# A change to a kernel

A Trainium2 kernel in raw Bass. Each change is traced through the code before it is run; then its result is given, and at the end why.

## The inputs

From the reference program:

~~~python
kernel_name = 'mk_gnn_preln_d4_gnn_r8_6a350a'
~~~

The reference program's inputs, by name, type and shape:

~~~text
x: float32 [6250, 128]
src: int32 [100000]
dst: int32 [100000]
L0_gnn_W1: float32 [3, 128, 128]
L0_gnn_b1: float32 [3, 128]
L0_gnn_W2: float32 [3, 128, 128]
L0_gnn_b2: float32 [3, 128]
L0_gnn_g: float32 [3, 2, 128]
L0_gnn_be: float32 [3, 2, 128]
L0_gnn_rm: float32 [3, 2, 128]
L0_gnn_rv: float32 [3, 2, 128]
L1_gnn_W_msg: float32 [128, 128]
L1_gnn_b_msg: float32 [128]
L1_gnn_W_att: float32 [256, 1]
L1_gnn_b_att: float32 [1]
L1_gnn_W_ih: float32 [384, 128]
L1_gnn_b_ih: float32 [384]
L1_gnn_W_hh: float32 [384, 128]
L1_gnn_b_hh: float32 [384]
L1_gnn_gamma: float32 [128]
L1_gnn_beta: float32 [128]
L2_gnn_enc_w1: float32 [128, 128]
L2_gnn_enc_b1: float32 [128]
L2_gnn_enc_w2: float32 [128, 128]
L2_gnn_enc_b2: float32 [128]
L2_gnn_conv_w: float32 [5, 128, 128]
L2_gnn_gru_wih: float32 [384, 128]
L2_gnn_gru_whh: float32 [384, 128]
L2_gnn_gru_bih: float32 [384]
L2_gnn_gru_bhh: float32 [384]
L2_gnn_dec_w1: float32 [128, 128]
L2_gnn_dec_b1: float32 [128]
L2_gnn_dec_w2: float32 [128, 128]
L2_gnn_dec_b2: float32 [128]
L3_gnn_W: float32 [128, 128]
L3_gnn_b: float32 [128]
~~~

## The kernel

This version passes the check below. Parts that the changes do not touch are left out, as marked.

~~~python
from collections import defaultdict
from contextlib import ExitStack, contextmanager
from dataclasses import dataclass
import numpy as np
import concourse.bass as bass
from concourse import mybir
F32 = mybir.dt.float32
BF16 = mybir.dt.bfloat16
U8 = mybir.dt.uint8
U16 = mybir.dt.uint16
I16 = mybir.dt.int16
F16 = mybir.dt.float16
# ... lines 13 to 19 left out
D = 128
P = 128
NB = -(-N // P)
NP = NB * P
# ... lines 24 to 28 left out
SLOTS = 7
# ... lines 30 to 32 left out
PARTS = [(0, 4), (4, 3)]
PAIR = 2 * P
NCHUNK = (NB + 1) // 2
# ... lines 36 to 38 left out
HALF_BYTES = 13 * PAIR
# ... lines 40 to 44 left out
MOST_BANKS = 7
# ... lines 46 to 54 left out
WIDE_SLOTS = 3
CUT_SLOTS = 3
HEAD = 6
TAKE_AT = 1
# ... lines 59 to 64 stand in the diff
    return half * HALF_COLS[0] - LEAD[half]
KEY_BASE = 0x20000000
PAD_KEY = 0x28000000
MAGIC = float(3 << 22)
EDGE_P, EDGE_L = 125, 800
LOG_FREE = 10
# ... lines 71 to 74 left out
TILE = 256
# ... lines 76 to 109 left out
def scratch(nc, ctx, name, shape, dt=F32):
    return ctx.enter_context(nc.sbuf_tensor(f"{name}_{nc.next_id()}", shape, dt))
class Count:
    def __init__(self, engine, sem):
        self.engine, self.sem, self.n = engine, sem, 0
    def up(self):
        self.n += 1
        return 1
class Sorter:
    def __init__(self, ch):
        self.ch, self.e = ch, ch.engine
# ... lines 121 to 124 left out
    def stage(self, source, target, bit, c0=0, c1=FREE):
# ... lines 126 to 128 left out
    def turn(self, source, target, bit, c0=0, c1=FREE, falls=True):
# ... lines 130 to 132 left out
        for n in range(2 if falls else 1):
            (a, b), (lo, hi) = runs(source, n), runs(target, n)
            turned, kept = (b, a) if n == 0 else (a, b)
# ... lines 136 to 139 left out
def sort_edges(nc, net, src, dst, many, hot, loads):
    ps = net.ps
    matrices, vectors, directs, x = loads
# ... lines 143 to 147 left out
    with ExitStack() as tmp, stage(nc, *names) as (block, s):
        def sb(name, shape, dt=F32):
            return scratch(nc, tmp, name, shape, dt)
# ... lines 151 to 156 left out
        A = [sb(f"lines{b}", [P, FREE]) for b in (0, 1)]
        B = [sb(f"columns{b}", [P, FREE]) for b in (0, 1)]
# ... lines 159 to 186 left out
        def _(e):
# ... lines 188 to 221 left out
            at = 0
# ... lines 223 to 425 left out
    ps = net.ps
# ... lines 427 to 481 left out
    ps = net.ps
# ... lines 483 to 486 left out
        def sb(name, shape, dt):
            return scratch(nc, ctx, name, shape, dt)
# ... lines 489 to 674 left out
        def sb(name, shape, dt):
            return scratch(nc, ctx, name, shape, dt)
# ... lines 677 to 688 left out
class Net:
    def __init__(self, nc, ctx):
        self.nc, self.ctx = nc, ctx
        sb = self.sb
        self.hT = sb("hT", [P, NP])
        self.xN = sb("xN", [P, NP])
        self.ident = sb("ident", [P, P])
        self.zero = sb("zero", [P, 512], BF16)
        self.eps = sb("eps", [P, 1])
        self.root_power = sb("root_power", [P, 2])
        self.ps = ctx.enter_context(nc.psum_tensor("ps", [P, 8, 512], F32))
    def use_counts(self, ctx, count, more):
        self.count, self.more = count, more
        self.aggT = scratch(self.nc, ctx, "aggT", [P, NP])
        self.hN = scratch(self.nc, ctx, "hN", [P, 2 * NP])
        self.ring = scratch(self.nc, ctx, "ring", [P, SLOTS, HALF_BYTES], U8)
    def sb(self, name, shape, dt=F32):
        return self.ctx.enter_context(self.nc.sbuf_tensor(name, shape, dt))
# ... lines 707 to 720 left out
    def rsqrt(ch, y, var, root, t):
        e = ch.engine
        e.reciprocal(y, root).then_inc(ch.sem, ch.up()); e.wait_ge(ch.sem, ch.n)
        e.tensor_tensor(t, y, y, ALU.mult).then_inc(ch.sem, ch.up()); e.wait_ge(ch.sem, ch.n)
        e.scalar_tensor_tensor(t, var, LN_EPS, t, ALU.add, ALU.mult).then_inc(ch.sem, ch.up()); e.wait_ge(ch.sem, ch.n)
        e.tensor_scalar(t, t, -0.5, 1.5, ALU.mult, ALU.add).then_inc(ch.sem, ch.up()); e.wait_ge(ch.sem, ch.n)
        e.tensor_tensor(y, y, t, ALU.mult).then_inc(ch.sem, ch.up()); e.wait_ge(ch.sem, ch.n)
    def norm(self, add, before=None):
        nc, ps = self.nc, self.ps
# ... lines 730 to 793 left out
                e.sem_inc(s["stats"])
# ... lines 795 to 834 left out
        nc, ps = self.nc, self.ps
# ... lines 836 to 883 left out
        table, row = self.count_rows(plane)
# ... lines 885 to 901 left out
        nc, ps = self.nc, self.ps
        turns = NB // SLOTS
        first = plane == 0
# ... lines 905 to 921 left out
            def run(e, body, begin=lambda half: None, end=lambda half: None):
                begin(0)
                loops = turns - 1 if first else turns
                with e.Fori(0, loops) as kk:
                    body(kk, kk, first, 0)
                if first:
                    body(turns - 1, turns - 1, False, 0)
                end(0)
                begin(1)
                with e.Fori(0, turns) as kk:
                    body(kk + turns, kk, False, 1)
                end(1)
# ... lines 934 to 1093 left out
    def dense(self, source, layers, target, first_relu=False):
        nc, ps = self.nc, self.ps
        L = len(layers)
# ... lines 1097 to 1139 left out
        nc, ps = self.nc, self.ps
# ... lines 1141 to 1207 left out
        nc, ps = self.nc, self.ps
# ... lines 1209 to 1226 left out
    def attend(self, msg, scores, source_scores, gate_room, plane=0):
        nc, ps = self.nc, self.ps
# ... lines 1229 to 1233 left out
        with ExitStack() as tmp, stage(nc, *names, credited=credited) as (block, s):
# ... lines 1235 to 1251 left out
            def _(e):
                e.wait_ge(cleared, 1)
                for half in (0, 1):
                    with e.Fori(0, turns) as kk:
                        for j in range(SLOTS):
                            n = kk * SLOTS + (half * NB + j)
                            for c, (w0, size) in enumerate(MM_CHUNKS[half]):
# ... lines 1259 to 1261 left out
                                e.activation(gate[:, w0:w0 + size], scores[:, o:o + size], ACT.Sigmoid,
                                             bias=source_scores[:, bass.ds(kk * SLOTS + j, 1)])\
# ... lines 1264 to 1317 left out
    def batch_norm(self, gamma, beta):
# ... lines 1319 to 1323 left out
        with ExitStack() as tmp, stage(nc, "passed", "dve", "stats", "root", "inv", "done") as (block, s):
            def sb(n, shape):
                return scratch(nc, tmp, n, shape)
            stats, mv = sb("bn_st", [P, parts, 6]), sb("bn_mv", [P, 2])
            root, inv, t, scale, shift = (sb(f"bn_{n}", [P, 1]) for n in ("root", "inv", "t", "scale", "shift"))
# ... lines 1329 to 1337 left out
                e.sem_inc(s["stats"])
# ... lines 1339 to 1343 left out
                e.sem_inc(s["inv"])
            @block.scalar
            def _(e):
# ... lines 1347 to 1349 left out
                with e.Fori(0, NSLAB) as i:
                    e.activation(self.hT[:, bass.ds(i * SLAB, SLAB)], self.hT[:, bass.ds(i * SLAB, SLAB)], ACT.Identity,
                                 scale=scale[:, 0:1], bias=shift[:, 0:1]).then_inc(s["done"], 1)
                e.wait_ge(s["done"], NSLAB)
    def finish(self, out):
        nc, ps = self.nc, self.ps
        with ExitStack() as tmp, stage(nc, "passed", "store", *pairs("cut"), credited=pairs("turned", "added")) as (block, s):
            part = self.pieces(tmp)
            def cols(i, u):
# ... lines 1359 to 1417 left out
@dataclass(frozen=True)
class Enter:
    gru: object
    gamma: object
# ... lines 1422 to 1427 stand in the diff
@dataclass(frozen=True)
class Chunk:
    first: int
    blocks: int
# ... lines 1432 to 1441 left out
    def cols(self):
        return slice(self.first * P, (self.first + self.blocks) * P)
    @property
    def size(self):
        return self.blocks * P
class Flow:
# ... lines 1448 to 1454 stand in the diff
        self.need = [[0] * NB for _ in layers]
        made = 0
        ahead = HEAD if enter is None else HEAD + ENTER["source"]
        for q in range(3):
            for b, n in self.chunk_blocks(q):
                made += 1
                at = b - ahead - (enter is not None and b == 0)
                self.head.append(Chunk(b, n, -1, -1, at, -made, 0, 0, at + ahead - HEAD, made, 0))
        if enter is not None:
            ahead += 2 * len(self.head) + LAG + WIDE_SLOTS
            for j, c in enumerate(self.head):
                self.chunks.append(Chunk(c.first, c.blocks, -2, -1, 2 * j - ahead, j + 1, j % 2, int(j > 0), 0, 0, 0))
        self.before = len(self.chunks)
        for n in range(len(layers)):
            for q in range(3):
# ... lines 1470 to 1476 stand in the diff
                                             at + LAG, made, late))
        self.starting, self.turning = defaultdict(list), defaultdict(list)
        for c in self.chunks:
            self.starting[c.at].append(c)
        for c in self.head + self.chunks[self.before:]:
            if c.layer + 1 < len(layers):
                if c.layer < 0 or self.kinds[c.layer] != "decode":
                    self.turning[c.product].append(c)
                    self.products = c.made
# ... lines 1486 to 1494 stand in the diff
        return self.enter.gru if c.layer < 0 else self.layers[c.layer]
    def gated_due(self, g):
        return [c for c in self.starting[g] if c.layer < 0 or self.kinds[c.layer] in ("gru", "decode")]
# ... lines 1498 to 1507 left out
    def taken(self, third, upto):
        done = [sum(len(self.takes(t)[i]) for t in range(third)) for i in (0, 1)]
        return [done[i] + sum(c < upto for c in self.takes(third)[i]) for i in (0, 1)]
    def run(self):
        net, nc, ps = self.net, self.net.nc, self.net.ps
# ... lines 1513 to 1518 stand in the diff
            "high", "hi", "lo", "wide_act", "wide_dve", "used", "summed", "took_dve", "took_act", "product", "kept",
# ... lines 1520 to 1534 stand in the diff
                bn_stats = net.hN[:, NP:NP + 6 * NB].rearrange("p (k n) -> p k n", n=6)
                inv, off, root = ([scratch(nc, tmp, f"{m}{u}", [P, 2]) for u in (0, 1)] for m in ("inv", "off", "root"))
            rows = net.ring[:, :, :].rearrange("p j f -> p (j f)")[:, 0:ROW_SLOTS * ROW_BYTES].rearrange("p (j f) -> p j f", f=ROW_BYTES)
            def source(layer, k, n=1):
# ... lines 1539 to 1544 left out
            def along(row, n):
                return row.rearrange("p (a f) -> p a f", a=1).to_broadcast([P, n, P])
# ... lines 1547 to 1551 left out
            def _(e):
# ... lines 1553 to 1555 left out
                def store(e, q):
                    blocks = self.chunk_blocks(q)
                    groups = [blocks[i:i + 1] for i in range(len(blocks))] if q == 2 else [blocks]
                    at = sum(len(self.chunk_blocks(j)) for j in range(q))
# ... lines 1560 to 1587 left out
            def _(e):
                ch = Count(e, s["pool"])
                def inverse_root(y, t, m, var):
                    e.tensor_scalar(t, var, LN_EPS, None, ALU.add).then_inc(ch.sem, ch.up()); e.wait_ge(ch.sem, ch.n)
                    e.tensor_tensor(y, t, net.root_power[:, 0:y.shape[1]], ALU.pow).then_inc(ch.sem, ch.up()); e.wait_ge(ch.sem, ch.n)
                    e.tensor_tensor(t, y, y, ALU.mult).then_inc(ch.sem, ch.up())
# ... lines 1594 to 1600 stand in the diff
                        e.tensor_tensor(bn[:, 2:3], bn[:, 2:3], bn[:, 3:4], ALU.mult).then_inc(ch.sem, ch.up()); e.wait_ge(ch.sem, ch.n)
                        e.tensor_tensor(bn[:, 5:6], bn[:, 2:3], self.enter.gamma, ALU.mult).then_inc(ch.sem, ch.up()); e.wait_ge(ch.sem, ch.n)
                        e.tensor_tensor(bn[:, 6:7], bn[:, 0:1], bn[:, 5:6], ALU.mult).then_inc(ch.sem, ch.up()); e.wait_ge(ch.sem, ch.n)
                        e.tensor_tensor(bn[:, 7:8], self.enter.beta, bn[:, 6:7], ALU.subtract).then_inc(s["factors"], 1)
                    for c in self.entering_at(g - ENTER["root"]):
                        u = c.made % 2
                        y, t, m = inv[u][:, 0:c.blocks], root[u][:, 0:c.blocks], off[u][:, 0:c.blocks]
                        e.wait_ge(s["seen"], 2 * c.made - 1)
                        if c.made > 2:
# ... lines 1610 to 1616 stand in the diff
                    if g >= CUT_SLOTS:
                        e.wait_ge(s["used"], g - CUT_SLOTS + 1)
                    e.tensor_tensor(lo[:, g % CUT_SLOTS, :], source(n, k), high[:, g % CUT_SLOTS, :].bitcast(F32), ALU.subtract)\
                        .then_inc(s["lo"], 1)
                    for c in self.due(g - CHAIN["scaled"], "decode"):
# ... lines 1622 to 1628 stand in the diff
                        e.tensor_tensor(y, y, t, ALU.mult).then_inc(ch.sem, ch.up()); e.wait_ge(ch.sem, ch.n)
                        e.tensor_tensor(m, mean, y, ALU.mult).then_inc(ch.sem, ch.up()); e.wait_ge(ch.sem, ch.n)
                        e.tensor_scalar(m, m, -1.0, None, ALU.mult).then_inc(s["scaled"], 1)
                    for c in self.due(g - CHAIN["bias"], "decode"):
                        e.wait_ge(s["kept"], c.made)
# ... lines 1634 to 1636 left out
            def _(e):
                for g in self.steps:
                    if 0 <= g < total:
# ... lines 1640 to 1643 left out
                        early = True
                        for c, (w0, size) in enumerate(SUMS[q]):
                            if early and w0 + size > BY_ACT[q]:
                                e.wait_ge(s["wide_dve"], g + 1)
                                early = False
# ... lines 1649 to 1680 left out
                    for c in self.entering_at(g - ENTER["coded"]):
# ... lines 1682 to 1684 left out
                        if c.made > 2:
                            e.wait_ge(s["entered"], c.made - 2)
                        e.matmul(ps[:, 6, 0:c.size], self.enter.dense[0][0], room[2][c.made % 2][:, 0:c.size], start=True, stop=True)\
                            .then_inc(s["coded"], 1)
                    for c in self.entering_at(g - ENTER["encoded"]):
                        e.wait_ge(s["code"], min(c.made + 1, len(self.head)))
                        if c.made > 1:
# ... lines 1692 to 1698 stand in the diff
                            if act:
                                e.wait_ge(s["took_act"], act)
                        bank = 0 if c.lane else 5
                        if c.layer >= 0 and self.kinds[c.layer] == "out":
                            if c.late > 1 + c.apart:
                                e.wait_ge(s["done"], c.late - 1 - c.apart)
# ... lines 1705 to 1710 left out
                        elif gated:
                            gru = self.step(c)
# ... lines 1713 to 1721 left out
                                .then_inc(s["gates"], 1)
                        else:
                            if c.turn > 1 + c.apart:
                                e.wait_ge(s["mid" if L > 1 else "next"], c.turn - 1 - c.apart)
# ... lines 1726 to 1731 stand in the diff
                        e.matmul(ps[:, 1 if c.lane else 6, 0:c.size], layers[c.layer][1][0], room[0][c.turn % 2][:, 0:c.size],
                                 start=True, stop=True).then_inc(s["second"], 1)
                    for c in self.due(g - CHAIN["hidden"], "decode"):
                        e.wait_ge(s["next"], c.turn)
                        e.wait_ge(s["kept"], self.products)
# ... lines 1737 to 1778 left out
            def _(e):
                for g in self.steps:
                    if 0 <= g < total:
# ... lines 1782 to 1786 left out
                        e.wait_ge(s[f"row{g % ROW_SLOTS}"], g // ROW_SLOTS * 16 + 16)
                        if g >= WIDE_SLOTS:
                            e.wait_ge(s["used"], g - WIDE_SLOTS + 1)
                        widen(e.copy, g, 0, BY_ACT[q]).then_inc(s["wide_act"], 1)
                    if g >= NB and g % NB == TAKE_AT and g // NB <= last_third:
                        take(e, g // NB - 1, self.takes(g // NB - 1)[1], "took_act")
# ... lines 1793 to 1799 stand in the diff
                            if c.turn > 2:
                                e.wait_ge(s["next"], c.turn - 2)
                            for i in (0, 1):
                                e.activation(room[i][u][:, 0:c.size], ps[:, bank, i * PAIR:i * PAIR + c.size], ACT.Sigmoid,
                                             bias=self.step(c).b_sum[i]).then_inc(s["rz"], 1)
                        else:
                            _, func, scale, bias = layers[c.layer][0]
                            e.wait_ge(s["first"], c.turn)
                            if L > 1 and c.turn > 2:
                                e.wait_ge(s["second"], c.turn - 2)
                            out = room[0][u][:, 0:c.size] if L > 1 else net.hT[:, c.cols]
                            e.activation(out, ps[:, bank, 0:c.size], func, scale=scale, bias=bias)\
# ... lines 1812 to 1818 stand in the diff
                            e.activation(room[2][u][:, 0:c.size], room[2][u][:, 0:c.size], ACT.Tanh, bias=self.step(c).b_in[2])\
                                .then_inc(s["new"], 1)
                        elif L > 1:
                            _, func, scale, bias = layers[c.layer][1]
                            e.wait_ge(s["second"], c.turn)
                            e.activation(net.hT[:, c.cols], ps[:, 1 if c.lane else 6, 0:c.size], func, scale=scale, bias=bias)\
                                .then_inc(s["next"], 1)
                    for c in self.entering_at(g - ENTER["normal"]):
# ... lines 1827 to 1829 left out
                        e.activation(room[0][c.made % 2][:, 0:c.size], net.hT[:, c.cols], ACT.Identity, scale=bn[:, 5:6],
                                     bias=bn[:, 7:8]).then_inc(s["normal"], 1)
# ... lines 1832 to 1836 left out
                    for c in self.entering_at(g - ENTER["code"]):
                        _, func, _, bias = self.enter.dense[0]
                        e.wait_ge(s["coded"], c.made)
                        if c.made > 2:
                            e.wait_ge(s["encoded"], c.made - 2)
                        e.activation(mid[c.made % 2][:, 0:c.size], ps[:, 6, 0:c.size], func, bias=bias).then_inc(s["code"], 1)
                    for c in self.entering_at(g - ENTER["entered"]):
# ... lines 1844 to 1849 stand in the diff
                            e.wait_ge(s["opened"], c.late - 2)
                        e.activation(mid[c.late % 2][:, 0:c.size], ps[:, SOURCE, 0:c.size], ACT.Relu,
                                     bias=layers[c.layer].after.first[1]).then_inc(s["relu"], 1)
                    for c in self.due(g - CHAIN["opened"], "decode"):
                        e.wait_ge(s["biased"], c.late)
                        e.activation(mid[c.late % 2][:, 0:c.size], mid[c.late % 2][:, 0:c.size], ACT.Sigmoid).then_inc(s["opened"], 1)
                    for c in self.due(g - CHAIN["kept"], "decode"):
                        u = c.late % 2
                        e.wait_ge(s["scaled"], c.late)
                        for b in range(c.blocks):
                            ins = e.activation(source(c.layer + 1, c.first + b), net.xN[:, (c.first + b) * P:(c.first + b + 1) * P],
                                               ACT.Relu, scale=inv[u][:, b:b + 1], bias=off[u][:, b:b + 1])
                        ins.then_inc(s["kept"], 1)
                    for c in self.turning[behind]:
                        if c.layer < 0 and self.enter is not None:
# ... lines 1865 to 1871 stand in the diff
                ch = Count(e, s["dve"])
                for g in self.steps:
                    if 0 <= g < total:
# ... lines 1875 to 1904 left out
                                e.tensor_tensor(h, h, new, ALU.add).then_inc(s["next"], 1)
# ... lines 1906 to 1913 left out
                                e.tensor_tensor(h, h, new, ALU.add).then_inc(s["next"], 1)
                            else:
                                e.tensor_tensor(h, h, new, ALU.add).then_inc(ch.sem, ch.up()); e.wait_ge(ch.sem, ch.n)
                                e.tensor_scalar(h, h, 0.0, None, ALU.max).then_inc(s["next"], 1)
# ... lines 1918 to 1939 left out
                            e.tensor_copy(source(0, c.first, c.blocks), ps[:, SOURCE, 0:c.size]).then_inc(s["kept"], 1)
# ... lines 1941 to 1945 left out
                    for c in self.due(g - CHAIN["scaled"], "decode"):
# ... lines 1947 to 1955 left out
                        for b in range(c.blocks):
                            e.bn_aggr(mv[u][:, b, :], stats[u][:, b, :]).then_inc(s["spread"], 1)
                    for c in self.due(g - WIDE_SLOTS, "out"):
                        x = net.xN[:, c.cols]
# ... lines 1960 to 1965 stand in the diff
                    e.wait_ge(s["done"], self.chunks[-1].late)
def program(nc, a, out):
    count = nc.dram_tensor("count", [NP, ROW], U8, kind="Internal").ap()
    more = nc.dram_tensor("more", [(PLANES - 1) * NP, ROW], U8, kind="Internal").ap()
    with ExitStack() as ctx:
        net = Net(nc, ctx)
        sb = net.sb
# ... lines 1973 to 1975 left out
        names, matrices = {}, []
        for key, blocks in (("1ih", gates(a["L1_gnn_W_ih"])), ("1hh", gates(a["L1_gnn_W_hh"])),
                            ("2e1", [a["L2_gnn_enc_w1"]]), ("2e2", [a["L2_gnn_enc_w2"]]),
                            ("2ih", gates(a["L2_gnn_gru_wih"])), ("2hh", gates(a["L2_gnn_gru_whh"])),
                            ("2d1", [a["L2_gnn_dec_w1"]]), ("2d2", [a["L2_gnn_dec_w2"]]), ("3", [a["L3_gnn_W"]])):
            names[key] = range(len(matrices), len(matrices) + len(blocks))
            matrices += blocks
        def column(v):
# ... lines 1984 to 1990 left out
        b_att = sb("b_att", [P, 1])
        b_msg = sb("b_msg", [P, D])
        w_msg = sb("w_msg", [P, D + 1])
        att_rep = sb("att_rep", [P, P])
# ... lines 1995 to 2003 left out
        directs = [(b_msg[:, :], a["L1_gnn_b_msg"].rearrange("(a f) -> a f", a=1).to_broadcast([P, D])),
                   (w_msg[:, 0:D], a["L1_gnn_W_msg"])]
        layers0, steps = 3, 5
        w12 = sb("w12", [P, layers0, 2, D])
# ... lines 2008 to 2013 stand in the diff
            vectors += [(by_layer(vec[:, 0, :])[:, :, n], v.rearrange("l f -> f l"))]
        for q, v in enumerate((a["L0_gnn_g"], a["L0_gnn_be"], a["L0_gnn_rm"], a["L0_gnn_rv"])):
# ... lines 2016 to 2025 stand in the diff
            e.tensor_tensor(bn[:, 1, :], bn[:, 1, :], vec[:, 1, :], ALU.mult).then_inc(ch.sem, ch.up()); e.wait_ge(ch.sem, ch.n)
            e.tensor_tensor(bn[:, 3, :], vec[:, 0, :], vec[:, 3, :], ALU.subtract).then_inc(ch.sem, ch.up()); e.wait_ge(ch.sem, ch.n)
            e.tensor_tensor(bn[:, 3, :], bn[:, 3, :], bn[:, 1, :], ALU.mult).then_inc(ch.sem, ch.up()); e.wait_ge(ch.sem, ch.n)
# ... lines 2029 to 2035 stand in the diff
                def _(e):
                    e.tensor_tensor(b1s[:, :], b1i[:, :], b1h[:, :], ALU.add).then_inc(s["one"], 1)
                    e.tensor_tensor(b2s[:, :], b2i[:, :], b2h[:, :], ALU.add).then_inc(s["one"], 1)
# ... lines 2039 to 2051 stand in the diff
        encoder = [(wt("2e1")[0], ACT.Relu, 1.0, e1[:, :]), (wt("2e2")[0], ACT.Identity, 1.0, e2[:, :])]
        def gated_layer():
            scores = net.hN[:, 0:NP]
            gate_room = net.hN[:, NP:NP + HALF_BYTES]
            net.norm(add=True)
            with nc.sbuf_tensor(f"msg_{nc.next_id()}", [P, NP], F32) as msg:
                net.messages(msg, w_msg[:, :], b_msg[:, :], b_att[:, 0:1], source_scores)
                net.target_scores(att_rep[:, :], scores)
                net.attend(msg, scores, source_scores, gate_room)
                if net.many_planes:
                    net.other_planes(lambda plane: net.attend(msg, scores, source_scores, gate_room, plane))
        def encode():
            net.gru(wt("1ih"), wt("1hh"), *gru_biases(b1i, b1h, b1s))
            net.batch_norm(gam[:, :], bet[:, :])
            net.norm(add=True)
            net.dense(net.hT, encoder, net.hT)
        def decode():
            net.dense(net.hT, [(wt("2d1")[0], ACT.Relu, 1.0, d1[:, :]), (wt("2d2")[0], ACT.Sigmoid, 1.0, d2[:, :])], net.hT,
# ... lines 2070 to 2081 stand in the diff
                 weights=[w_steps[:, n, :] for n in range(steps)],
                 enter=Enter(Gru(wt("1ih"), wt("1hh"), *gru_biases(b1i, b1h, b1s)), gam[:, :], bet[:, :], encoder)).run()
        flag = nc.values_load(many[0:1, 0:1], min_val=0, max_val=1)
        with nc.If(flag > 0):
# ... lines 2086 to 2116 left out
~~~

## The check

Each version is built for the chip and then run in the instruction-level simulator with its race detector on. The run must end, and the outputs must be finite and agree with the reference within bounds. A version can fail by a data race, a semaphore race, a deadlock, NaN or inf, wrong values, a read of memory that it has not written, or a refusal by the build. The simulator fills memory that was never written with NaN and refuses most reads of bytes that still belong to an earlier tile.

## Change 1, to the kernel above

~~~diff
--- before.py
+++ after.py
@@ -59,6 +59,8 @@
 LAG = 4
 CHAIN = {"hidden": 5, "decoded": 7, "relu": 8, "biased": 10, "opened": 11, "scaled": 12, "kept": 14, "bias": 17}
 STORE_AT = 15
+LEAVE = {"first": 0, "relu": 3, "second": 4, "shift": 7, "seen": 7, "root": 8, "even": 11, "turned": 12, "state": 15, "message": 16, "score": 18,
+         "sent": 19, "scored": 21}
 ENTER = {"normal": 0, "turned": 0, "added": 2, "root": 3, "even": 5, "back": 5, "plain": 7, "coded": 7, "code": 9, "encoded": 10, "entered": 12, "source": 12}
 EVERY = 4
 def first_column(half):
@@ -1422,6 +1424,15 @@
     beta: object
     dense: list
 @dataclass(frozen=True)
+class Leave:
+    first: tuple
+    second: tuple
+    message: tuple
+    target: object
+    target_scores: object
+    source_scores: object
+    messages: object
+@dataclass(frozen=True)
 class Out:
     weight: object
     out: object
@@ -1448,7 +1459,7 @@
     def __init__(self, net, layers, weights=None, add_self=False, enter=None):
         self.net, self.layers, self.weights, self.add_self, self.enter = net, layers, weights, add_self, enter
         self.gated = isinstance(layers[0], Gru)
-        self.kinds = ["dense" if isinstance(l, list) else "out" if isinstance(l, Out) else "decode" if l.after else "gru"
+        self.kinds = ["dense" if isinstance(l, list) else "leave" if isinstance(l, Leave) else "out" if isinstance(l, Out) else "decode" if l.after else "gru"
                       for l in layers]
         self.total = 3 * len(layers) * NB
         self.head, self.chunks = [], []
@@ -1470,7 +1481,8 @@
                 third = 3 * n + q
                 base, tail = (third + 1) * NB, third + 1 == 3 * len(layers)
                 for j, (b, nb) in enumerate(self.chunk_blocks(q)):
-                    at = base + (TAKE_AT + 1 + 2 * j if tail else 1 + EVERY * j)
+                    spaced = 2 if tail and self.kinds[n] != "leave" else EVERY
+                    at = base + (TAKE_AT + 1 if tail else 1) + spaced * j
                     made += n + 1 < len(layers)
                     late = 1 + sum(c.layer == n for c in self.chunks)
                     self.chunks.append(Chunk(b, nb, n, third, at, len(self.chunks) + 1, j % 2 if tail else 0, int(tail and j > 0),
@@ -1486,9 +1498,13 @@
                 for b in range(c.first, c.first + c.blocks):
                     self.need[c.layer + 1][b] = c.made
         self.entering = {c.at: c for c in self.head} if enter is not None else {}
-        self.steps = range(-ahead, self.chunks[-1].at + LAG + WIDE_SLOTS + 1)
+        self.steps = range(-ahead, self.chunks[-1].at + (LEAVE["scored"] if self.kinds[-1] == "leave" else LAG + WIDE_SLOTS) + 1)
     def due(self, g, kind):
         return [c for c in self.starting[g] if c.layer >= 0 and self.kinds[c.layer] == kind]
+    def leaves_before(self, g):
+        return sum(c.at < g for c in self.chunks if self.kinds[c.layer] == "leave")
+    def blocks_upto(self, c):
+        return sum(d.blocks for d in self.chunks if d.layer == c.layer and d.late <= c.late)
     def entering_at(self, g):
         return [self.entering[g]] if g in self.entering else []
     def step(self, c):
@@ -1513,6 +1529,8 @@
         total, gated, layers, add_self = self.total, self.gated, self.layers, self.add_self
         L = 0 if gated else len(layers[0])
         final = layers[-1].out if self.kinds[-1] == "out" else None
+        leaving = self.kinds[-1] == "leave"
+        dense = sum(self.kinds[c.layer] == "dense" for c in self.chunks)
         last_third = 3 * len(layers)
         SOURCE = 7
         names = [f"row{j}" for j in range(ROW_SLOTS)] + [
@@ -1520,15 +1538,16 @@
             "first", "second", "mid", "gates", "rz", "pre", "new", "next", "dve",
             "hidden", "relu", "decoded", "biased", "opened", "spread", "pool", "scaled", "biases", "last", "done", "store",
             "measured", "power", "factors", "normal", "turned", "added", "seen", "rooted", "even", "back", "plain",
-            "coded", "code", "encoded", "entered"]
+            "coded", "code", "encoded", "entered", *[f"lv_{n}" for n in LEAVE if leaving]]
         with ExitStack() as tmp, stage(nc, *names) as (block, s):
             wide = scratch(nc, tmp, "wide", [P, WIDE_SLOTS, ROW_BYTES], F32R)
             high = scratch(nc, tmp, "high", [P, CUT_SLOTS, P], I32)
             hi = scratch(nc, tmp, "hi", [P, CUT_SLOTS, P], F32R)
             lo = scratch(nc, tmp, "lo", [P, CUT_SLOTS, P], F32R)
-            room = [[scratch(nc, tmp, f"room{i}{u}", [P, PAIR]) for u in (0, 1)] for i in range(3 if gated else 1)]
+            room = [[scratch(nc, tmp, f"room{i}{u}", [P, PAIR]) for u in (0, 1)] for i in range(3 if gated or leaving else 1)]
             if final is not None:
                 mid = [scratch(nc, tmp, f"mid{u}", [P, PAIR]) for u in (0, 1)]
+            if final is not None or leaving:
                 stats = [scratch(nc, tmp, f"stats{u}", [P, 2, 6]) for u in (0, 1)]
                 mv = [scratch(nc, tmp, f"mv{u}", [P, 2, 2]) for u in (0, 1)]
                 bn = scratch(nc, tmp, "bn", [P, 8])
@@ -1594,7 +1613,7 @@
                     e.tensor_scalar(m, var, LN_EPS, -0.5, ALU.add, ALU.mult).then_inc(ch.sem, ch.up()); e.wait_ge(ch.sem, ch.n)
                     e.tensor_tensor(t, t, m, ALU.mult).then_inc(ch.sem, ch.up()); e.wait_ge(ch.sem, ch.n)
                     e.tensor_scalar(t, t, 1.5, None, ALU.add).then_inc(ch.sem, ch.up()); e.wait_ge(ch.sem, ch.n)
-                for g in range(self.steps[0], total):
+                for g in self.steps:
                     if self.enter is not None and g == self.head[0].at - 1:
                         e.wait_ge(s["measured"], 1)
                         inverse_root(bn[:, 2:3], bn[:, 3:4], bn[:, 4:5], bn[:, 1:2])
@@ -1610,7 +1629,17 @@
                             e.wait_ge(s["even"], c.made - 2)
                         inverse_root(y, t, m, mv[u][:, 0:c.blocks, 1])
                         e.tensor_tensor(y, y, t, ALU.mult).then_inc(s["rooted"], 1)
-                    if g < 0:
+                    for c in self.due(g - LEAVE["root"], "leave"):
+                        u = c.late % 2
+                        y, t, m = inv[u][:, 0:c.blocks], root[u][:, 0:c.blocks], off[u][:, 0:c.blocks]
+                        e.wait_ge(s["lv_seen"], self.blocks_upto(c))
+                        if c.late > 2:
+                            e.wait_ge(s["lv_even"], c.late - 2)
+                        inverse_root(y, t, m, mv[u][:, 0:c.blocks, 1])
+                        e.tensor_tensor(y, y, t, ALU.mult).then_inc(ch.sem, ch.up()); e.wait_ge(ch.sem, ch.n)
+                        e.tensor_tensor(m, mv[u][:, 0:c.blocks, 0], y, ALU.mult).then_inc(ch.sem, ch.up()); e.wait_ge(ch.sem, ch.n)
+                        e.tensor_scalar(m, m, -1.0, None, ALU.mult).then_inc(s["lv_root"], 1)
+                    if not 0 <= g < total:
                         continue
                     n, q, k = self.where(g)
                     e.wait_ge(s["high"], g + 1)
@@ -1622,7 +1651,7 @@
                         u = c.late % 2
                         mean, var = (mv[u][:, 0:c.blocks, i] for i in (0, 1))
                         y, t, m = inv[u][:, 0:c.blocks], root[u][:, 0:c.blocks], off[u][:, 0:c.blocks]
-                        e.wait_ge(s["spread"], sum(d.blocks for d in self.chunks if d.layer == c.layer and d.late <= c.late))
+                        e.wait_ge(s["spread"], self.blocks_upto(c))
                         if c.late > 2:
                             e.wait_ge(s["kept"], c.made - 2)
                         inverse_root(y, t, m, var)
@@ -1692,7 +1721,55 @@
                             e.wait_ge(s["entered"], c.made - 1)
                         e.matmul(ps[:, 6, PAIR:PAIR + c.size], self.enter.dense[1][0], mid[c.made % 2][:, 0:c.size], start=True, stop=True)\
                             .then_inc(s["encoded"], 1)
+                    for c in self.due(g - LEAVE["first"], "leave"):
+                        dve, _ = self.taken(c.third, MOST_BANKS)
+                        e.wait_ge(s["took_dve"], dve)
+                        if c.late > 1:
+                            e.wait_ge(s["lv_relu"], c.late - 1)
+                        scored = self.leaves_before(c.at - LEAVE["score"])
+                        if scored:
+                            e.wait_ge(s["lv_scored"], scored)
+                        e.matmul(ps[:, 4, 0:c.size], layers[c.layer].first[0], net.aggT[:, c.cols], start=True, stop=True)\
+                            .then_inc(s["lv_first"], 1)
+                    for c in self.due(g - LEAVE["second"], "leave"):
+                        e.wait_ge(s["lv_relu"], c.late)
+                        if c.late > 1:
+                            e.wait_ge(s["lv_shift"], c.late - 1)
+                        else:
+                            e.wait_ge(s["mid"], dense)
+                        for b in range(c.blocks):
+                            ins = e.matmul(ps[:, 5, b * P:(b + 1) * P], room[0][c.late % 2][:, b * P:(b + 1) * P],
+                                           layers[c.layer].second[0], start=True, stop=True)
+                        ins.then_inc(s["lv_second"], 1)
+                    for c in self.due(g - LEAVE["turned"], "leave"):
+                        e.wait_ge(s["lv_even"], c.late)
+                        if c.late > 1:
+                            e.wait_ge(s["lv_state"], c.late - 1)
+                        else:
+                            e.wait_ge(s["next"], dense)
+                        for b in range(c.blocks):
+                            ins = e.transpose(ps[:, 6, b * P:(b + 1) * P], room[2][c.late % 2][:, b * P:(b + 1) * P], net.ident[:, :])
+                        ins.then_inc(s["lv_turned"], 1)
+                    for c in self.due(g - LEAVE["message"], "leave"):
+                        e.wait_ge(s["lv_state"], c.late)
+                        if c.late > 1:
+                            e.wait_ge(s["lv_sent"], c.late - 1)
+                        else:
+                            e.wait_ge(s["kept"], self.products)
+                        for b in range(c.blocks):
+                            ins = e.matmul(ps[:, 7, b * (D + 1):(b + 1) * (D + 1)], net.hT[:, (c.first + b) * P:(c.first + b + 1) * P],
+                                           layers[c.layer].message[0], start=True, stop=True)
+                        ins.then_inc(s["lv_message"], 1)
+                    for c in self.due(g - LEAVE["score"], "leave"):
+                        e.wait_ge(s["lv_state"], c.late)
+                        e.wait_ge(s["lv_relu"], self.leaves_before(g + 1))
+                        if c.late > 1:
+                            e.wait_ge(s["lv_scored"], c.late - 1)
+                        e.matmul(ps[:, 4, 0:c.size], layers[c.layer].target, net.hT[:, c.cols], start=True, stop=True)\
+                            .then_inc(s["lv_score"], 1)
                     for c in self.starting[g]:
+                        if c.layer >= 0 and self.kinds[c.layer] == "leave":
+                            continue
                         if c.third >= 0:
                             dve, act = self.taken(c.third, MOST_BANKS)
                             e.wait_ge(s["took_dve"], dve)
@@ -1726,6 +1803,8 @@
                             e.matmul(ps[:, bank, 0:c.size], layers[c.layer][0][0], net.aggT[:, c.cols], start=True, stop=True)\
                                 .then_inc(s["first"], 1)
                     for c in self.starting[g - 1] if L > 1 else ():
+                        if self.kinds[c.layer] == "leave":
+                            continue
                         e.wait_ge(s["mid"], c.turn)
                         if c.turn > 1 + c.apart:
                             e.wait_ge(s["next"], c.turn - 1 - c.apart)
@@ -1793,7 +1872,7 @@
                     behind = g - WIDE_SLOTS
                     for c in self.starting[behind]:
                         bank, u = 0 if c.lane else 5, c.turn % 2
-                        if c.layer >= 0 and self.kinds[c.layer] == "out":
+                        if c.layer >= 0 and self.kinds[c.layer] in ("out", "leave"):
                             continue
                         if gated:
                             e.wait_ge(s["gates"], c.turn)
@@ -1812,7 +1891,7 @@
                                 .then_inc(s["mid" if L > 1 else "next"], 1)
                     for c in self.starting[behind - 1]:
                         u = c.turn % 2
-                        if c.layer >= 0 and self.kinds[c.layer] == "out":
+                        if c.layer >= 0 and self.kinds[c.layer] in ("out", "leave"):
                             continue
                         if gated:
                             e.wait_ge(s["pre"], c.turn)
@@ -1844,6 +1923,30 @@
                         _, func, _, bias = self.enter.dense[1]
                         e.wait_ge(s["encoded"], c.made)
                         e.activation(net.hT[:, c.cols], ps[:, 6, PAIR:PAIR + c.size], func, bias=bias).then_inc(s["entered"], 1)
+                    for c in self.due(g - LEAVE["relu"], "leave"):
+                        _, func, scale, bias = layers[c.layer].first
+                        e.wait_ge(s["lv_first"], c.late)
+                        if c.late > 2:
+                            e.wait_ge(s["lv_second"], c.late - 2)
+                        else:
+                            e.wait_ge(s["second"], dense)
+                        e.activation(room[0][c.late % 2][:, 0:c.size], ps[:, 4, 0:c.size], func, scale=scale, bias=bias)\
+                            .then_inc(s["lv_relu"], 1)
+                    for c in self.due(g - LEAVE["even"], "leave"):
+                        u = c.late % 2
+                        e.wait_ge(s["lv_root"], c.late)
+                        if c.late > 2:
+                            e.wait_ge(s["lv_turned"], c.late - 2)
+                        for b in range(c.blocks):
+                            ins = e.activation(room[2][u][:, b * P:(b + 1) * P], net.xN[:, (c.first + b) * P:(c.first + b + 1) * P],
+                                               ACT.Relu, scale=inv[u][:, b:b + 1], bias=off[u][:, b:b + 1])
+                        ins.then_inc(s["lv_even"], 1)
+                    for c in self.due(g - LEAVE["state"], "leave"):
+                        e.wait_ge(s["lv_turned"], c.late)
+                        e.copy(net.hT[:, c.cols], ps[:, 6, 0:c.size]).then_inc(s["lv_state"], 1)
+                    for c in self.due(g - LEAVE["scored"], "leave"):
+                        e.wait_ge(s["lv_score"], c.late)
+                        e.copy(layers[c.layer].target_scores[:, c.cols], ps[:, 4, 0:c.size]).then_inc(s["lv_scored"], 1)
                     for c in self.due(g - CHAIN["relu"], "decode"):
                         e.wait_ge(s["hidden"], c.late)
                         if c.late > 2:
@@ -1865,7 +1968,9 @@
                             continue
                         e.wait_ge(s["product"], c.made)
                         e.copy(source(c.layer + 1, c.first, c.blocks), ps[:, SOURCE, 0:c.size]).then_inc(s["kept"], 1)
-                if final is None:
+                if leaving:
+                    e.wait_ge(s["lv_scored"], self.chunks[-1].late)
+                elif final is None:
                     e.wait_ge(s["next"], self.chunks[-1].turn)
             @block.vector
             def _(e):
@@ -1960,6 +2065,33 @@
                         e.wait_ge(s["last"], c.late)
                         e.wait_ge(s["biases"], c.late)
                         e.tensor_tensor(x, ps[:, 0 if c.lane else 5, 0:c.size], x, ALU.add).then_inc(s["done"], 1)
+                    for c in self.due(g - LEAVE["shift"], "leave"):
+                        u = c.late % 2
+                        e.wait_ge(s["lv_second"], c.late)
+                        e.tensor_tensor(room[1][u][:, 0:c.size].rearrange("p (b f) -> p b f", f=P),
+                                        ps[:, 5, 0:c.size].rearrange("p (b f) -> p b f", f=P),
+                                        along(layers[c.layer].second[1], c.blocks), ALU.add).then_inc(s["lv_shift"], 1)
+                        e.wait_ge(s["lv_shift"], c.late)
+                        e.scalar_tensor_tensor(net.xN[:, c.cols], room[1][u][:, 0:c.size], 0.0, net.xN[:, c.cols], ALU.max, ALU.add)\
+                            .then_inc(ch.sem, ch.up())
+                        e.wait_ge(ch.sem, ch.n)
+                        for b in range(c.blocks):
+                            e.bn_stats(stats[u][:, b, :], net.xN[:, (c.first + b) * P:(c.first + b + 1) * P]).then_inc(ch.sem, ch.up())
+                        e.wait_ge(ch.sem, ch.n)
+                        if c.late > 2:
+                            e.wait_ge(s["lv_root"], c.late - 2)
+                        for b in range(c.blocks):
+                            e.bn_aggr(mv[u][:, b, :], stats[u][:, b, :]).then_inc(s["lv_seen"], 1)
+                    for c in self.due(g - LEAVE["sent"], "leave"):
+                        made = ps[:, 7, 0:c.blocks * (D + 1)].rearrange("p (b f) -> p b f", f=D + 1)
+                        _, row, column = layers[c.layer].message
+                        e.wait_ge(s["lv_message"], c.late)
+                        e.tensor_scalar(layers[c.layer].source_scores[:, c.first:c.first + c.blocks].rearrange("p (b a) -> p b a", a=1),
+                                        made[:, :, D:D + 1], column, None, ALU.add).then_inc(ch.sem, ch.up())
+                        e.tensor_tensor(layers[c.layer].messages[:, c.cols].rearrange("p (b f) -> p b f", f=P), made[:, :, 0:D],
+                                        along(row, c.blocks), ALU.add).then_inc(ch.sem, ch.up())
+                        e.wait_ge(ch.sem, ch.n)
+                        e.sem_inc(s["lv_sent"])
                 if gated and final is None:
                     e.wait_ge(s["next"], self.chunks[-1].turn)
                 if final is not None:
@@ -2008,6 +2140,7 @@
         vec = sb("vec", [P, 5, 2 * layers0])
         bn = sb("bn", [P, 4, 2 * layers0])
         w_steps = sb("w_steps", [P, steps, D])
+        d2_row, b3_row = sb("d2_row", [P, D]), sb("b3_row", [P, D])
         def by_layer(tile):
             return tile.rearrange("p (l n) -> p l n", n=2)
         for n, v in enumerate((a["L0_gnn_b1"], a["L0_gnn_b2"])):
@@ -2016,10 +2149,24 @@
             vectors += [(vec[:, 1 + q, :], v.rearrange("l n f -> f (l n)"))]
         for n, m in enumerate((a["L0_gnn_W1"], a["L0_gnn_W2"])):
             directs += [(w12[:, :, n, :], m.rearrange("l i o -> i l o"))]
-        d2_row, b3_row = sb("d2_row", [P, D]), sb("b3_row", [P, D])
         directs += [(row[:, :], a[name].rearrange("(a f) -> a f", a=1).to_broadcast([P, D]))
                     for row, name in ((d2_row, "L2_gnn_dec_b2"), (b3_row, "L3_gnn_b"))]
         directs += [(w_steps[:, :, :], a["L2_gnn_conv_w"].rearrange("l i o -> i l o"))]
+        last_shift = sb("last_shift", [P, D])
+        net.wT = sb("wT", [P, len(matrices), P])
+        early = ExitStack()
+        rows_bn = scratch(nc, early, "rows_bn", [P, 7, D])
+        for q, v in enumerate((a["L0_gnn_b2"][layers0 - 1, :], *[a[f"L0_gnn_{name}"][layers0 - 1, 1, :] for name in ("g", "be", "rm", "rv")])):
+            directs += [(rows_bn[:, q, :], v.rearrange("(a f) -> a f", a=1).to_broadcast([P, D]))]
+        def norm_rows(ch):
+            e = ch.engine
+            shift, gain, mean, var, scale, t = (rows_bn[:, n, :] for n in (0, 1, 3, 4, 5, 6))
+            net.rsqrt(ch, scale, var, t, t)
+            e.tensor_tensor(scale, scale, gain, ALU.mult).then_inc(ch.sem, ch.up()); e.wait_ge(ch.sem, ch.n)
+            e.tensor_tensor(shift, shift, mean, ALU.subtract).then_inc(ch.sem, ch.up())
+            e.tensor_tensor(w12[:, layers0 - 1, 1, :], w12[:, layers0 - 1, 1, :], scale, ALU.mult).then_inc(ch.sem, ch.up()); e.wait_ge(ch.sem, ch.n)
+            e.tensor_tensor(shift, shift, scale, ALU.mult).then_inc(ch.sem, ch.up()); e.wait_ge(ch.sem, ch.n)
+            e.tensor_tensor(last_shift[:, :], shift, rows_bn[:, 2, :], ALU.add).then_inc(ch.sem, ch.up()); e.wait_ge(ch.sem, ch.n)
         def norm_factors(ch, vec, bn):
             e = ch.engine
             net.rsqrt(ch, bn[:, 1, :], vec[:, 4, :], bn[:, 0, :], bn[:, 2, :])
@@ -2029,7 +2176,6 @@
             e.tensor_tensor(bn[:, 3, :], bn[:, 3, :], vec[:, 2, :], ALU.add).then_inc(ch.sem, ch.up()); e.wait_ge(ch.sem, ch.n)
         def wt(key):
             return [net.wT[:, i, :] for i in names[key]]
-        net.wT = sb("wT", [P, len(matrices), P])
         def before_counts(spread):
             with stage(nc, "one", "root", "dve") as (block, s):
                 @block.vector
@@ -2039,13 +2185,16 @@
                     e.tensor_copy(att_rep[:, :], w_att[:, 1:2].to_broadcast([P, P])).then_inc(s["one"], 1)
                     e.wait_ge(s["one"], 3)
                     ch = Count(e, s["dve"])
-                    e.wait_ge(s["root"], 1)
+                    e.wait_ge(s["root"], 2)
                     norm_factors(ch, vec, bn)
+                    norm_rows(ch)
                 @block.scalar
                 def _(e):
                     e.activation(bn[:, 0, :], vec[:, 4, :], ACT.Sqrt, bias=net.eps[:, 0:1]).then_inc(s["root"], 1)
+                    e.activation(rows_bn[:, 6, :], rows_bn[:, 4, :], ACT.Sqrt, bias=net.eps[:, 0:1]).then_inc(s["root"], 1)
             net.norm(add=False, before=spread)
         build_counts(nc, net, a["src"], a["dst"], count, many[:, :], (matrices, vectors, directs, a["x"]), before_counts)
+        early.close()
         source_scores = sb("source_scores", [P, NB])
         def gru_biases(b_in, b_state, b_sum):
             return [[b[:, g:g + 1] for g in range(3)] for b in (b_in, b_state, b_sum)]
@@ -2070,12 +2219,16 @@
                       first_relu=True)
             net.norm(add=True)
         def layer_scales(n):
-            return [(w12[:, n, m, :], ACT.Relu, bn[:, 1, 2 * n + m:2 * n + m + 1], bn[:, 3, 2 * n + m:2 * n + m + 1]) for m in (0, 1)]
+            return [(w12[:, n, m, :], ACT.Relu, 1.0 if (n, m) == (layers0 - 1, 1) else bn[:, 1, 2 * n + m:2 * n + m + 1],
+                     bn[:, 3, 2 * n + m:2 * n + m + 1]) for m in (0, 1)]
         with ExitStack() as room:
             net.use_counts(room, count, more)
             net.many_planes = False
-            Flow(net, [layer_scales(n) for n in range(layers0)], add_self=True).run()
-            gated_layer()
+            scores, messages = net.aggT, net.hN[:, NP:2 * NP]
+            leave = Leave(layer_scales(layers0 - 1)[0], (w12[:, layers0 - 1, 1, :], last_shift[:, :]), (w_msg[:, :], b_msg[:, :], b_att[:, 0:1]),
+                          att_rep[:, :], scores, source_scores, messages)
+            Flow(net, [layer_scales(n) for n in range(layers0 - 1)] + [leave], add_self=True).run()
+            net.attend(messages, scores, source_scores, net.hN[:, 0:HALF_BYTES])
             step, decoded = [Gru(wt("2ih"), wt("2hh"), *gru_biases(b2i, b2h, b2s), after=after)
                              for after in (None, Decode((wt("2d1")[0], d1[:, :]), (wt("2d2")[0], d2_row[:, :]), b3_row[:, :]))]
             Flow(net, [step] * (steps - 1) + [decoded, Out(wt("3")[0], out)],
~~~

### Trace

1. Hunks in order.
- `LEAVE` adds step offsets. `Leave` adds a dataclass. `kinds` gains "leave".
- Chunk spacing in the tail becomes `EVERY` for leave chunks. `steps` is lengthened to `LEAVE["scored"]`. `leaves_before` and `blocks_upto` are new.
- `run` adds `lv_*` semaphores, three `room` pairs, and `stats`/`mv`/`bn` when leaving.
- Pool loop runs over all `steps` and gains the LayerNorm root.
- PE gains first (bank 4), second (bank 5), turned (bank 6), message (bank 7), score (bank 4). The dense paths skip leave chunks.
- ACT gains relu, even, state, scored. Its final wait changes.
- DVE gains shift/stats and sent.
- `program` adds `last_shift`, a temporary `rows_bn` and `norm_rows`. It moves `wT` and replaces `gated_layer()` by a `Leave` layer plus `attend`, with scores in `aggT` and messages in `hN[:, NP:2*NP]`.

2. Sizes. `HALF_BYTES = 13 * PAIR` is 26 blocks, and `turns = NB // SLOTS` needs a multiple of 7. NB = 49 fits, so NP = 6272. The three thirds of layer 2 are third numbers 6, 7 and 8. Chunks of third 6 start at 344, 348, and so on; those of third 7 at 393 onward; the tail at 443 onward.

3. Setup values. `rows_bn` rows are b2, g, be, rm, rv, then scale and t. ACT writes `rows_bn[:, 6, :]` as the square root of row 4, and `root` is now awaited at 2. `net.rsqrt(ch, scale, var, t, t)` reads root in the reciprocal before overwriting t, with a wait between. Then scale becomes inverse root times g, the W2 columns are multiplied by it, and `last_shift` is (b2 - rm) * scale + be. The unwaited subtract is covered by the next wait on `ch.n`. The fallback reads the same folded W2, and `layer_scales` gives it scale 1.0 for (2, 1), so both paths agree.

4. Stack order. `rows_bn` opens after `wT` and `last_shift`, and `early.close()` precedes `source_scores`. The frees are last in, first out. `norm_rows` is last used inside `build_counts`. Whether the loads finish before `before_counts` is in left-out lines; the new entries travel in the same `directs` list. Space grows about 4 KiB there, before `aggT`, `hN` and `ring` exist. In the flow `room` grows by 4096 bytes, but the later gated flow holds those rooms and `mid` as well.

5. Can PE block for ever in score? At g = c.at + 18 it waits `lv_relu` for all chunks with at <= g. A chunk starting at exactly g would need ACT step g + 3. ACT's `widen` there needs `used` >= g + 1, which the sums of step g supply, and relu precedes scored in ACT's text. Within a third 18 is no multiple of 4, so the nearest start is g - 2, with relu at ACT step g + 1. No cycle.

6. Does `first` ever wait for something behind it? `leaves_before(c.at - 18)` covers chunks with at <= c.at - 19, whose score was issued before this step. Their copy lies at ACT step at most c.at + 2, before relu of c at c.at + 3. For c.at = 364 the latest such chunk is 344: score at 362, copy at 365, relu of 364 at 367. It proceeds.

7. Bank 4 between first and score: score waits every issued relu; a later first waits every issued score's copy; successive scores wait `lv_scored`. Access alternates in full.

8. Does bank 4 also hold running sums? Dense work in non-tail chunks uses banks 5, 6 and 7, so the sums hold 0 to 4 at most. Leave chunks run during thirds 7 and 8. With 25 pairs split as 19, 16 and 14 blocks, only q = 0 passes 2048 columns, and q = 1 and 2 stay in banks 0 to 3. `SUMS` and `chunk_blocks` are left out, so this split is an inference. Under it the wait on `took_dve` frees bank 4 if VectorE takes it.

9. `dve, _ = self.taken(...)` drops the `took_act` wait that the other paths make with `if act:`. Is `aggT` partly written by ACT here? `takes` is left out. The guard shows some flows have no ACT takes, so an empty list fits. Were it nonempty for the tail, the first chunk at 443 would read `aggT` without a `took_act` wait. This stays open as the main risk.

10. Banks 5, 6, 7 at their first leave use: `mid` >= dense, `next` >= dense, `kept` >= `self.products`. These cover the ACT reads of the earlier tenants. Afterwards `lv_shift`, `lv_state` and `lv_sent` of the preceding chunk release them. `lv_sent` is raised only after `e.wait_ge(ch.sem, ch.n)`, so both reads have finished.

11. Buffer reuse. `room[0]` waits `second` >= dense, then `lv_second` two back. `room[2]` waits `lv_turned` two back. `inv`/`off` wait `lv_even`, and `mv` waits `lv_root`. `lv_seen` rises once per block, and `blocks_upto` counts blocks: for the first block and the pair after it it asks 1, then 3. `room[1]` is VectorE alone, with `lv_shift` awaited before the read, which meets the Trainium skill's VectorE warning that a same-engine read-after-write needs a semaphore. `xN` reaches ACT through `lv_seen`, Pool, `lv_root`.

12. Arithmetic. First gives features by nodes; second uses it as the stationary operand, giving nodes by features, with `last_shift` along rows. Then max 0 and add into `xN`, bn_stats over 128 features, Relu with inverse root and minus mean times it, transpose into `hT`. Relu matches the decode path's `kept`; `norm` itself is partly hidden. Message output is 2 x 129 = 258 fp32, inside one bank. Each VectorE instruction reads only one PSUM tensor, and Pool reads SBUF only.

13. Placement. `bn_stats` in `hN[:, NP:]` suggests source 0 is the first half, so layer 2 also reads the first half while messages fill the second. `attend` puts its gate in `hN[:, 0:HALF_BYTES]`, 3328 columns, below NP. Scores in `aggT`: the copy to `c.cols` follows relu, which awaited `lv_first`, so the old sums have been read. If `attend` writes its result to `aggT` per half, half 1 reads other columns; its output lines are left out.

14. Ends. `steps` reaches at + 21 inclusive, so the last scored copy runs. ACT waits for it, and VectorE waited its own sends. Pool's `continue` outside 0 to total comes after the root block, so tail roots are issued.

15. Weighing: nothing printed forces a failure. The riskiest new access is the reuse of bank 4, closed by `e.wait_ge(s["lv_relu"], self.leaves_before(g + 1))` together with `lv_scored`. The remaining doubt is the dropped `took_act` wait or a sum in bank 4. The forecast is a pass.

Verdict before the run: it passes the check (chance of passing: 68 in 100).

### Result

The version passed the check. It also gave the right result on a Trainium2 chip.

## Why change 1 passed

A near version deadlocked:

~~~text
DeadlockException: Deadlock detected!
simulate(): machine quiescent with 13 timeline(s) still parked — deadlock:
  Core 0: PE waits for ACT, ACT waits for PE.
  The program has branches, so an instruction said to be still to come may never run.
  Core 0: PE is stuck at I-12404 (Matmult, kernel.py:1729): lv_scored_4105 (Sem168) is 0 and must be >= 1. ACT I-16509 (TensorCopy, kernel.py:1946) would add 1, but comes 35 instructions after I-16456, where ACT is stuck; 24 more instructions would add to it.
[cut]
~~~

From that version to this one:

~~~diff
--- before.py
+++ after.py
@@ -1502,4 +1502,6 @@
     def due(self, g, kind):
         return [c for c in self.starting[g] if c.layer >= 0 and self.kinds[c.layer] == kind]
+    def leaves_before(self, g):
+        return sum(c.at < g for c in self.chunks if self.kinds[c.layer] == "leave")
     def blocks_upto(self, c):
         return sum(d.blocks for d in self.chunks if d.layer == c.layer and d.late <= c.late)
@@ -1725,6 +1727,7 @@
                         if c.late > 1:
                             e.wait_ge(s["lv_relu"], c.late - 1)
-                        if c.late > 3:
-                            e.wait_ge(s["lv_scored"], c.late - 3)
+                        scored = self.leaves_before(c.at - LEAVE["score"])
+                        if scored:
+                            e.wait_ge(s["lv_scored"], scored)
                         e.matmul(ps[:, 4, 0:c.size], layers[c.layer].first[0], net.aggT[:, c.cols], start=True, stop=True)\
                             .then_inc(s["lv_first"], 1)
@@ -1760,5 +1763,5 @@
                     for c in self.due(g - LEAVE["score"], "leave"):
                         e.wait_ge(s["lv_state"], c.late)
-                        e.wait_ge(s["lv_relu"], min(c.late + 4, self.chunks[-1].late))
+                        e.wait_ge(s["lv_relu"], self.leaves_before(g + 1))
                         if c.late > 1:
                             e.wait_ge(s["lv_scored"], c.late - 1)
~~~

The weakest place is PSUM bank 4, used by `lv_first`/`lv_relu` and by `lv_score`/`lv_scored`, with both matmuls on PE's own queue. A wait in the earlier matmul must never ask for something PE issues later.

Leave chunks start every 4 steps, and a chunk's score is issued 18 steps after its first. In the near version the fourth chunk's first, at step 356, waited `lv_scored` >= `c.late-3` = 1. The first chunk's score comes at 344 + 18 = 362, later in PE's program. The message shows PE at a Matmult with `lv_scored` 0 and 1 needed, while ACT's copy lies 35 instructions past its own stop, where ACT waits for PE (likely on `used` or `lv_first`).

`scored = self.leaves_before(c.at - LEAVE["score"])` counts only chunks whose score already stands earlier on PE: at 356 none, at 364 one (score 362).

The score side had a second such fault, not run: `min(c.late + 4, ...)` makes the seventh chunk (start 368, score 386) wait for relu 11, whose first starts at 393. `leaves_before(g + 1)` asks only for firsts already issued.

The rule comes from the code's issue order and the message. The step numbers assume NB = 49, and 393 for the eleventh chunk also assumes ten chunks in the layer's first third; the message's 1 + 24 increments give 25 leave chunks, which fits.

The trace in hindsight. Step 6 decided it, with steps 5 and 7: it tested whether a first waits for a score behind it, and its numbers recount (344, score 362, copy 365, relu of 364 at 367). Step 15 put the score-side wait first and the first-side one only as `lv_scored`, though step 6 had the latter. Steps 2, 8, 9 and 13 rested on left-out lines: NB = 49, the 19, 16, 14 split, `takes`, the source half and the output of `attend`. The run settles the doubts of steps 8, 9 and 13 for this program: no race with ACT takes or sums in bank 4 and no overwritten messages or scores were found, and the chip gave the right result.

To carry over. When two matmuls of a software pipeline share a PSUM bank on one queue, work out from the start steps whether each cross-chunk wait counts only work that queue has already issued; a fixed chunk lag such as `c.late-3` must be checked against spacing and stage offset, also across gaps between groups.
